# A change to a kernel

A Trainium2 kernel in raw Bass for eight cores. Each change is traced through the code before it is run; then its result is given, and at the end why.

## The inputs

From the reference program:

~~~python
kernel_name = 'mk_decoder_preln_d2_seqx_r8_a4bdd4'
~~~

The reference program's inputs, by name, type and shape, before any split over the cores:

~~~text
x: float32 [128, 64, 128]
ctx_1024: float32 [128, 64, 128]
mask_BxSxS2_ff0: float32 [128, 64, 64]
L0_attn_Wq: float32 [128, 128]
L0_attn_bq: float32 [128]
L0_attn_Wk: float32 [128, 128]
L0_attn_bk: float32 [128]
L0_attn_Wv: float32 [128, 128]
L0_attn_bv: float32 [128]
L0_attn_Wo: float32 [128, 128]
L0_attn_bo: float32 [128]
L0_attn_phase: float32 [16, 3]
L0_attn_threshold: float32 []
L0_attn_temperature: float32 []
L0_ffn_gate_w: float32 [8, 128]
L0_ffn_gate_b: float32 [8]
L0_ffn_w1: float32 [8, 256, 128]
L0_ffn_b1: float32 [8, 256]
L0_ffn_w3: float32 [8, 256, 128]
L0_ffn_b3: float32 [8, 256]
L0_ffn_w2: float32 [8, 128, 128]
L0_ffn_b2: float32 [8, 128]
L0_ffn_sw1: float32 [256, 128]
L0_ffn_sb1: float32 [256]
L0_ffn_sw3: float32 [256, 128]
L0_ffn_sb3: float32 [256]
L0_ffn_sw2: float32 [128, 128]
L0_ffn_sb2: float32 [128]
L1_attn_basis_w: float32 [64, 128]
L1_attn_core: float32 [64, 64]
L1_attn_head_residual: float32 [16, 64, 64]
L1_attn_v_w: float32 [128, 128]
L1_attn_v_b: float32 [128]
L1_attn_o_w: float32 [128, 128]
L1_attn_o_b: float32 [128]
L1_xattn_ln_g: float32 [128]
L1_xattn_ln_b: float32 [128]
L1_xattn_cln_g: float32 [128]
L1_xattn_cln_b: float32 [128]
L1_xattn_Wq: float32 [128, 1024]
L1_xattn_Wkv: float32 [128, 128]
L1_xattn_Wout: float32 [1024, 128]
L1_xattn_W1: float32 [128, 1024]
L1_xattn_W2: float32 [512, 128]
L1_ffn_w12: float32 [8, 512, 128]
L1_ffn_w3: float32 [8, 128, 256]
L1_ffn_gate_w: float32 [8, 128]
~~~

## The kernel

This version passes the check below. Parts that the changes do not touch are left out, as marked.

~~~python
import math
from contextlib import ExitStack, contextmanager
import concourse.bass as bass
from concourse import mybir
F32 = mybir.dt.float32
F32R = mybir.dt.float32r
ALU = mybir.AluOpType
ACT = mybir.ActivationFunctionType
AX = mybir.AxisListType
CORES = 8
WHOLE_BATCH, S, D = 128, 64, 128
B = WHOLE_BATCH // CORES
TOK = B * S
P = 128
TILE = 2 * S
NT = TOK // TILE
ST = 512
JT = ST // TILE
H = 16
HD = D // H
HK = H * S
EPS = 1e-5
def wait(eng, sem, value):
    if value > 0:
        eng.wait_ge(sem, value)
def apart(eng, sem):
    eng.sem_inc(sem, 1)
def product_of_parts(pe, out, weights, moving):
    (w_high, w_low), (m_high, m_low) = weights, moving
    pe.matmul(out, w_high, m_high, start=True, stop=False)
    pe.matmul(out, w_high, m_low, start=False, stop=False)
    return pe.matmul(out, w_low, m_high, start=False, stop=True)
# ... lines 33 to 39 left out
        def sems(*parts):
            return [sem(part) for part in parts]
        def sb(part, shape, dtype=F32):
            return ctx.enter_context(nc.sbuf_tensor(f"{name}_{part}", shape, dtype))
# ... lines 44 to 54 left out
    def then(instruction, before=False):
# ... lines 56 to 62 left out
def at_ticks(eng, *stages):
    for tick in range(max(start + n for start, n, _ in stages)):
        for start, n, fn in stages:
            if 0 <= tick - start < n:
                fn(tick - start)
def each(ticks, fn, later=0):
    return [(tick + later, 1, lambda _, k=k: fn(k)) for k, tick in enumerate(ticks)]
def carve(memory, at, *shape):
    flat, names = memory[:, at:at + math.prod(shape)], "abcd"[:len(shape)]
    return flat if len(shape) == 1 else flat.rearrange(f"p ({' '.join(names)}) -> p {' '.join(names)}", **dict(zip(names[1:], shape[1:])))
def layer_norm(sb, sems, name, n, twice=False):
    stats, moments = sb(f"{name}_stats", [P, NT, 6]), sb(f"{name}_moments", [P, NT, 2])
    spread, rstd, shift = (sb(f"{name}_{x}", [P, NT]) for x in ("spread", "rstd", "shift"))
    power = sb(f"{name}_power", [P, n])
    stats_done, moments_done, inverting, shift_done, power_set, apart_dve, apart_pool = sems(*(
        f"{name}_{x}" for x in ("stats_done", "moments_done", "inverting", "shift_done", "power_set", "apart_dve", "apart_pool")))
# ... lines 79 to 93 left out
        start, then = chain_of(pool, inverting, STEPS, apart_pool)
# ... lines 95 to 107 left out
        start, then = chain_of(pool, inverting, STEPS, apart_pool)
# ... lines 109 to 129 left out
def first_layer(nc, io, kept, early):
    with phase(nc, "one") as (sb, ps, sem, sems, open_block):
        HP, W = H // 2, HD + 1
        E, EX, Y, R, RING, UP_RING = 8, 9, 10, 3, 5, 6
        LIMIT, ALPHA = 7.0, 1.702
# ... lines 135 to 140 left out
        x, q_all, vblock, scored, e, bias = kept.x, early.q_all, early.vblock, early.scored, early.e, early.bias
        down_memory = sb("down_memory", [P, EX * D])
        k_all, down = down_memory[:, 0:TOK], down_memory[:, :].rearrange("p (e d) -> p e d", d=D)
        top, inv = sb("top", [P, 2, H]), sb("inv", [P, 2, H])
        pt_memory = early.pt_memory
# ... lines 146 to 159 stand in the diff
        phases = tpms[:, 0:2 * HH].rearrange("p (n h) -> p n h", h=HH)
        quarters, of_query, of_key = tpms[:, 2 * HH:2 * HH + 2], tpms[:, 2 * HH + 2:2 * HH + 2 + S], tpms[:, 2 * HH + 2 + S:2 * HH + 2 + 2 * S]
# ... lines 162 to 167 left out
        crossed, xn, cwT = carve(r_memory, 0, 2, D), carve(r_memory, 2 * D, 2, D), carve(r_memory, ST, ST)
# ... lines 169 to 171 left out
        gate, gate_b = sb("gate", [P, E]), sb("gate_b", [P, E])
        up_b, down_b = sb("up_b", [P, EX, 4]), sb("down_b", [P, D])
        not_first = sb("not_first", [P, JT * E])
        xnT, xnT_high, xnT_low = kept.xnT, kept.xnT_high, kept.xnT_low
        LR = S
        basis, core, core_t = (kept.latent_w[:, n:n + w] for n, w in ((0, D), (D, LR), (D + LR, LR)))
        heads = kept.latent_w[:, D + 2 * LR:].rearrange("r (h s) -> r h s", s=LR)
        mx, total, share, above_n = (sb(n, [P, JT]) for n in ("mx", "total", "share", "above_n"))
        shifted, ex, score, biased, best, above, level, rank, picked = (
            sb(n, [P, JT, E]) for n in ("shifted", "ex", "score", "biased", "best", "above", "level", "rank", "picked"))
        cw = sb("cw", [P, NT, EX])
        bank = ps("bank", [P, 8, ST])
        S_BANK, PT_BANK, O_BANK, T_BANK, Q_BANK, K_BANK = 0, 2, 4, 5, 6, 7
        Y_BANK, R_BANK = Q_BANK, K_BANK
        H_BANK, EXPERT_BANK, FRONT_BANK, C_BANK = 0, 5, 7, O_BANK
# ... lines 187 to 196 left out
        step, angles_done, sines, cleared = sems("step", "angles_done", "sines", "cleared")
        warm_set, warmed, bound_ready, factors_ready, mask_done, bias_ready, xn_dve = sems(
            "warm_set", "warmed", "bound_ready", "factors_ready", "mask_done", "bias_ready", "xn_dve")
        xn_ready, t_done, xnT_ready, q_done, q_ready, k_done, k_ready, v_done, values_dve, values_act, spread_dve, spread_act, \
            spread_pool, bias_scaled = sems(
                "xn_ready", "t_done", "xnT_ready", "q_done", "q_ready", "k_done", "k_ready", "v_done", "values_dve",
                "values_act", "spread_dve", "spread_act", "spread_pool", "bias_scaled")
        s_done, added_bias, topped, shifted_ready, e_ready, pt_done, pt_ready, o_done, inverted, out_ready = sems(
            "s_done", "added_bias", "topped", "shifted_ready", "e_ready", "pt_done", "pt_ready", "o_done", "inverted", "out_ready")
        wide_ready, brow_done, brow_ready, rows_biased, squared, r_ready, r_done, rT_ready, ao_done, aoT_ready, y_done, x1_ready, \
            crossed_ready, multiplied, x2_ready = sems(
                "wide_ready", "brow_done", "brow_ready", "rows_biased", "squared", "r_ready", "r_done", "rT_ready", "ao_done",
                "aoT_ready", "y_done", "x1_ready", "crossed_ready", "multiplied", "x2_ready")
# ... lines 210 to 222 stand in the diff
        BIASED, LAST = 7, 2
        ROUTE, EXP_INPUT, PICKED = 12, 2, 7
        BY_VECTOR = range(2, JT)
        scale = HD ** -0.5
        BODY, LATER, ADD_LATER = 11, 3, 4
        LOGITS = (BODY, BODY + 5)
# ... lines 229 to 236 stand in the diff
        wide = lambda t: t[:, :, None].broadcast_to([P, JT, E])
        late = lambda tick, fn: ((tick, JT + 1, fn), (tick + JT + 2, NT - JT - 1, lambda k: fn(JT + 1 + k)))
        def values_of(s, c):
            copy = slice(c * S, (c + 1) * S)
            products = bank[copy, PT_BANK:PT_BANK + 2, :].rearrange("p b (t g c d) -> p (b t) g c d", g=HP, c=2, d=HD)[:, :, :, c, :]
            return vblock[copy, s * B // 2:(s + 1) * B // 2, :, c * W:c * W + HD], products
        def output_of(m):
            s, ei = divmod(m, EX)
            return s * Y + ei + (ei >= BIASED)
# ... lines 246 to 253 left out
        def latent_part(part, hf):
            return part[:, hf * HP // 2:(hf + 1) * HP // 2, :].rearrange("p g c -> p (g c)")
        @block.sync
        def _(sp):
            rows = io["x"].rearrange("p (t d) -> p t d", d=D)
            sp.dma_start(tpms[:, :], io["tpms"][:, :]).then_inc(tpms_in, 16)
# ... lines 260 to 265 stand in the diff
                             (gate_b[:, :], io["gate0_b"].partition_broadcast(P)), (up_b[:, :, :], io["up0_b"][:, :, :]),
                             (down_b[0:EX, :], io["down0_b"][:, :])):
                sp.dma_start(dst, src).then_inc(moe_in, 16)
            for g in range(EX // R):
                if g >= UP_RING // R:
                    sp.wait_ge(up_low_ready, (g + 1) * R - UP_RING)
                at = g * R % UP_RING
                sp.dma_start(up[:, at:at + R, :, :], io["up0"][:, g * R:(g + 1) * R, :, :]).then_inc(up_in[g], 16)
            for spread in (spread_dve, spread_act, spread_pool):
# ... lines 275 to 282 stand in the diff
            cross_set_up(pool)
# ... lines 284 to 287 left out
            for c in range(2):
# ... lines 289 to 295 stand in the diff
                s = step // 2
                pool.wait_ge(k_ready, s + 1)
                apart(pool, apart_pool)
                for h in BY_POOL[step]:
                    last = pool.tensor_scalar(kblock[:, h, half(s)], k_all[:, half(s)], head_mask[:, h:h + 1], 0.0, ALU.mult, ALU.add)
                last.then_inc(spread_pool, 1)
            def shift(i):
                pool.wait_ge(topped, i + 1)
                apart(pool, apart_pool)
                pool.tensor_tensor(by_head(scored[:, i % 2, :]), by_head(scored[:, i % 2, :]),
                                   top[:, i % 2, :, None].broadcast_to([P, H, S]), ALU.subtract).then_inc(shifted_ready, 1)
            def bias_rows(s):
# ... lines 308 to 315 left out
                pool.tensor_tensor(rows, rows, brow[:, None, :].broadcast_to([P, JT, D]), ALU.add).then_inc(rows_biased, 1)
            def part_rows(i):
                pool.wait_ge(front_high, i + 1)
                apart(pool, apart_pool)
                pool.wait_ge(front_ready, i + 1)
# ... lines 321 to 335 stand in the diff
                    apart(pool, apart_pool)
# ... lines 337 to 345 stand in the diff
                 lambda: pool.tensor_tensor(sums[:, 0:2, :], sums[:, 0:2, :], sums[:, 2:4, :], ALU.add),
                 lambda: pool.tensor_tensor(mean, sums[:, 0, :], sums[:, 1, :], ALU.add)),
# ... lines 348 to 360 stand in the diff
                    step_of().then_inc(latent_step, 1)
# ... lines 362 to 368 stand in the diff
        @block.tensor
        def _(pe):
            def mask_sums():
                pe.wait_ge(factors_ready, 1)
                for hf in range(2):
                    for c in range(2):
                        rows = slice(hf * S, hf * S + TERMS)
# ... lines 376 to 386 left out
            def project(s):
                pe.wait_ge(xnT_ready, s + 1)
                wait(pe, k_ready, s)
                pe.matmul(bank[:, K_BANK, :], wk, xnT0[:, s, :], start=True, stop=True).then_inc(k_done, 1)
                wait(pe, q_ready, s)
                pe.matmul(bank[:, Q_BANK, :], wq, xnT0[:, s, :], start=True, stop=True).then_inc(q_done, 1)
                wait(pe, values_dve, s)
                wait(pe, values_act, s)
                for b in range(B // 2):
                    for c in range(2):
                        last = pe.matmul(bank[c * S:(c + 1) * S, PT_BANK + b // 4, b % 4 * P:(b % 4 + 1) * P],
                                         xnT0[:, s, b * S:(b + 1) * S], wv, start=True, stop=True, tile_position=(0, c * S))
                last.then_inc(v_done, 1)
            def scores(i):
# ... lines 401 to 464 left out
            def gate_logits(s):
                pe.wait_ge(front_ready, (s + 1) * JT)
                pe.wait_ge(moe_in, 5 * 16)
                pe.wait_ge(out_ready, NT)
                wait(pe, c_ready, s)
                for j in range(JT):
                    t = s * JT + j
                    last = pe.matmul(bank[:, C_BANK, j * E:(j + 1) * E], xnT[:, tile(t)], gate[:, :], start=True, stop=True)
                last.then_inc(logits_done, 1)
            def turn_mix(s):
# ... lines 475 to 478 left out
            def hidden_products(m):
# ... lines 480 to 493 left out
            def outputs(m):
                for n in outputs_with(m):
# ... lines 496 to 500 left out
                    wait(pe, weighed_ready, n - 1)
                    if y == EX:
                        pe.wait_ge(c_ready, s + 1)
                    else:
                        pe.wait_ge(hidden_ready, m + 1)
                    for j in range(JT):
                        at = slice(j * P, (j + 1) * P)
                        if y == EX:
                            last = pe.matmul(bank[:, EXPERT_BANK + n % 2, at], cwT[0:EX, at], down_b[0:EX, :], start=True, stop=True)
                        else:
# ... lines 511 to 521 stand in the diff
                for j in range(JT):
                    last = pe.transpose(bank[:, NEXT_BANK, j * P:(j + 1) * P], kept.xn[:, j, :], ident)
                last.then_inc(next_done, 1)
            def ask(n):
                if n == 0:
                    pe.wait_ge(next_low, 1)
                    pe.wait_ge(first_ready, 4 * EX)
                    pe.wait_ge(product_ready, 4 * EX)
                if n >= 4:
                    pe.wait_ge((ask_act, ask_dve)[n % 2], (n - 4) // 2 + 1)
                product_of_parts(pe, bank[:, H_BANK + n % 4, :], (kept.w_high[:, n, :], kept.w_low[:, n, :]),
                                 (xnT_high[:, half(0)], xnT_low[:, half(0)])).then_inc(ask_done, 1)
            mask_sums()
            pe.wait_ge(project_in, 16)
# ... lines 536 to 545 stand in the diff
        def _(dve):
            count = [0]
# ... lines 548 to 551 left out
            row = lambda t: x[:, t, :]
# ... lines 553 to 580 left out
            def values(s):
                dve.wait_ge(cleared, 2)
                dve.wait_ge(v_done, s + 1)
                into, products = values_of(s, 0)
                dve.tensor_copy(into, products).then_inc(values_dve, 1)
            def spread_keys(step):
                s = step // 2
                dve.wait_ge(k_ready, s + 1)
                for h in BY_DVE[step]:
                    last = dve.tensor_scalar(kblock[:, h, half(s)], k_all[:, half(s)], head_mask[:, h:h + 1], None, ALU.mult)
                last.then_inc(spread_dve, 1)
# ... lines 592 to 611 left out
            def part_up(ei):
                dve.wait_ge(up_high_ready, ei + 1)
                dve.tensor_tensor(up_low[:, ei], up[:, ei % UP_RING], up_high[:, ei].bitcast(F32), ALU.subtract).then_inc(up_low_ready, 1)
# ... lines 615 to 620 left out
            def cross(i):
# ... lines 622 to 630 left out
            def route_scores(s):
                start_chain(s)
                dve.wait_ge(moe_in, 5 * 16)
                logits = bank[:, C_BANK, 0:JT * E].rearrange("p (j e) -> p j e", e=E)
                dve.wait_ge(logits_done, s + 1)
                then_route(dve.tensor_reduce(mx[:, :], logits, axis=AX.X, op=ALU.max))
                then_route(dve.tensor_tensor(shifted[:, :, :], logits, wide(mx), ALU.subtract))
            def route_pick(s):
                start_chain(s, EXP_INPUT)
                dve.wait_ge(exped, s + 1)
                then_route(dve.tensor_reduce(total[:, :], ex[:, :, :], axis=AX.X, op=ALU.add))
                then_route(dve.reciprocal(share[:, :], total[:, :]))
                then_route(dve.tensor_tensor(score[:, :, :], ex[:, :, :], wide(share), ALU.mult))
                then_route(dve.tensor_tensor(biased[:, :, :], score[:, :, :], gate_b[:, None, :].broadcast_to([P, JT, E]), ALU.add),
                           before=True)
                for j in range(JT):
                    last = dve.max(best[:, j, :], biased[:, j, :])
                then_route(last)
            def route_mix(s):
# ... lines 650 to 656 left out
                then_route(dve.tensor_tensor(rank[:, :, :], rank[:, :, :], wide(above_n), ALU.add))
                then_route(dve.scalar_tensor_tensor(out=level[:, :, :], in0=rank[:, :, :], scalar=2.0, in1=level[:, :, :],
# ... lines 659 to 665 stand in the diff
                    dve.wait_ge(first_ready, 2 * m + hf + 1)
                    dve.wait_ge(h_done, 4 * m + 2 * hf + 2)
                    wait(dve, hidden_ready, m - R + 1)
# ... lines 669 to 711 stand in the diff
                rows = x[:, JT:NT, :]
                dve.tensor_tensor(rows, weighed[:, n % RING], rows, ALU.add).then_inc(added, 1)
            def queries_next(n):
                dve.wait_ge(ask_done, n + 1)
                dve.tensor_copy(kept.qT[:, n * ST:(n + 1) * ST], bank[:, H_BANK + n % 4, :]).then_inc(ask_dve, 1)
# ... lines 717 to 726 left out
            dve.tensor_scalar(bqs[:, :], bq, scale, None, ALU.mult).then_inc(bias_scaled, 1)
            dve.wait_ge(x_in[1], 16)
            norm_measure(dve, row, 1)
            keys(0)
            spread_keys(0)
            spread_keys(1)
# ... lines 733 to 747 stand in the diff
            row = lambda t: x[:, t, :]
            def normalise(s):
                norm_apply(act, lambda t: xn0[:, t, :], row, s, xn_ready, of=range(JT) if s else range(BY_VECTOR.start))
# ... lines 751 to 753 left out
            def normalise_front(i):
                wait(act, front_done, i - 1)
                expert_apply(act, lambda t: xn[:, t % 2, :], row, i, rows_ready)
            def evacuate_rows(s):
                act.wait_ge(t_done, s + 1)
                act.activation(xnT0[:, s, :], bank[:, T_BANK, :], ACT.Copy).then_inc(xnT_ready, 1)
# ... lines 760 to 766 left out
            def values(s):
                act.wait_ge(cleared, 2)
                act.wait_ge(v_done, s + 1)
                into, products = values_of(s, 1)
                act.activation(into, products, ACT.Copy).then_inc(values_act, 1)
            def spread_keys(step):
                s = step // 2
                act.wait_ge(k_ready, s + 1)
                for h in BY_ACT[step]:
                    last = act.activation(kblock[:, h, half(s)], k_all[:, half(s)], ACT.Copy, scale=head_mask[:, h:h + 1])
                last.then_inc(spread_act, 1)
# ... lines 778 to 799 left out
            def evacuate_outputs(i):
                act.wait_ge(ao_done, i + 1)
                act.activation(aoT[:, tile(i)], bank[:, T_BANK, i % JT * P:(i % JT + 1) * P], ACT.Copy).then_inc(aoT_ready, 1)
            def front(i):
                act.wait_ge(front_done, i + 1)
                turned = bank[:, FRONT_BANK, i % JT * P:(i % JT + 1) * P]
                act.activation(xnT_high[:, tile(i)], turned, ACT.Copy).then_inc(front_high, 1)
                act.activation(xnT[:, tile(i)], turned, ACT.Copy).then_inc(front_ready, 1)
            def part_up(ei):
                act.wait_ge(up_in[ei // R], 16)
                act.activation(up_high[:, ei].rearrange("p b f -> p (b f)"), up[:, ei % UP_RING].rearrange("p b f -> p (b f)"), ACT.Copy)\
                    .then_inc(up_high_ready, 1)
            def route_exponentials(s):
                act.wait_ge(route, s * ROUTE + EXP_INPUT)
                act.activation(ex[:, :, :], shifted[:, :, :], ACT.Exp).then_inc(exped, 1)
# ... lines 815 to 824 stand in the diff
                for hf in range(2):
                    act.wait_ge(h_done, 4 * m + 2 * hf + 1)
                    wait(act, product_ready, 2 * (m - R) + hf + 1)
# ... lines 828 to 854 stand in the diff
            act.wait_ge(warm_set, 1)
            act.activation(warm[:, :], warm[:, :], ACT.Sin).then_inc(warmed, 1)
# ... lines 857 to 862 left out
            normalise(1)
            mask_logarithms()
            queries(0)
            spread_keys(0)
# ... lines 867 to 879 stand in the diff
        RING, UP_RING, UP_GROUP = 3, 4, 2
        x, xn, xnT, xnT_high, xnT_low = kept.x, kept.xn, kept.xnT, kept.xnT_high, kept.xnT_low
        ident, basis_t, wv, wo, wkv, bo, bv, gain, offset, cgain, coffset = (
            kept.weights[:, sum(SECOND_W[:n]):sum(SECOND_W[:n + 1])] for n in range(len(SECOND_W)))
        bv_wide, brow, warm = sb("bv_wide", [P, P]), sb("brow", [P, D]), sb("warm", [P, 1])
        w_high, w_low = kept.w_high, kept.w_low
        query_memory = kept.qT
        qT = carve(query_memory, 0, 2, HP, ST)
        first, hidden = carve(query_memory, 0, RING, 2, ST), carve(query_memory, RING * 2 * ST, RING, 2, ST)
        scored, e = (sb(n, [P, 2, HK]) for n in ("scored", "e"))
        top, total, inv = (sb(n, [P, 2, H]) for n in ("top", "total", "inv"))
        with ExitStack() as latent_only:
            early = lambda part, shape: latent_only.enter_context(nc.sbuf_tensor(f"two_{part}", shape, F32))
# ... lines 893 to 898 left out
        key_memory = sb("key_memory", [P, 2 * TOK])
        kblockx, down = carve(key_memory, 0, 2, TOK), carve(key_memory, 0, E, 2, D)
        v_high, v_low = (sb(n, [P, B, 2 * KV], F32R) for n in ("v_high", "v_low"))
        mask, wout = kept.mask, sb("wout", [P, HP, D])
# ... lines 903 to 908 left out
        feed, gated = carve(feed_memory, 0, C, ST), carve(feed_memory, C * ST, 2, ST)
        gate, not_first = sb("gate", [P, E]), sb("not_first", [P, JT * E])
        above_n, both = sb("above_n", [P, JT]), sb("both", [P, JT, 1])
        shifted, ex, biased, best, above, level, rank, picked = (
            sb(n, [P, JT, E]) for n in ("shifted", "ex", "biased", "best", "above", "level", "rank", "picked"))
        cw = sb("cw", [P, NT, E])
        bank = ps("bank", [P, 8, ST])
        two_banks = lambda at: bank[:, at:at + 2, :].rearrange("p b t -> p (b t)")
        S_BANK, PT_BANK, O_BANK, T_BANK, CONTEXT_BANK, YX_BANK, FRONT_BANK = 0, 2, 4, 5, 6, 6, 7
        FEED_BANKS, DOWN_BANK, H_BANK, EXPERT_BANK, LOGIT_BANK = (2, 4, 2, 4, 0, 0, 0, 0), (4, 0), 0, 4, (5, 6)
# ... lines 919 to 937 left out
        cn_ready, c_done, c_ready, kx_done, kx_act, kx_dve, vx_done, vx_high, vx_low = sems(
            "cn_ready", "c_done", "c_ready", "kx_done", "kx_act", "kx_dve", "vx_done", "vx_high", "vx_low")
# ... lines 940 to 951 left out
        apart_pool, apart_dve = sems("apart_pool", "apart_dve")
# ... lines 953 to 955 left out
        WIDE, BODY, LATER = 11, 22, 2
        ASK = (((2, range(0, 4)), (3, range(4, HP))), ((8, range(HP, HP + 2)), (9, range(HP + 2, HP + 4)), (10, range(HP + 4, 2 * HP))),
               ((14, range(2 * HP, 3 * HP)),))
        CONTEXT = (5, 8)
        FEED, DOWN = (11, 12, 13, 13, 19, 19, 20, 20), (14, 21)
        LOGITS = (BODY + 1, BODY + 5)
        MOE_SMALL = 2 * 16
        half = lambda s: slice(s * ST, (s + 1) * ST)
# ... lines 964 to 977 left out
        ASK_BANKS = (5, 6, 7, 5, 6, 7, 5, 6) + (0, 1, 0, 1, 2, 3, 0, 1) + (5, 6, 7, 5, 6, 7, 5, 6)
# ... lines 979 to 991 left out
        def asks(fn, chosen=slice(None), later=0):
            return [[(tick + later, 1, lambda _, steps=steps: [fn(n) for n in steps[chosen]]) for tick, steps in ticks] for ticks in ASK]
        def feeds(fn, steps=range(2 * C)):
# ... lines 995 to 1274 left out
            def gate_logits(s):
                pe.wait_ge(last_ready, (s + 1) * JT)
                pe.wait_ge(moe_in, MOE_SMALL)
                pe.wait_ge(*((oT_ready, NT) if s == 0 else (x6_ready, NT)))
                for j in range(JT):
                    last = pe.matmul(bank[:, LOGIT_BANK[s], j * E:(j + 1) * E], xnT[:, tile(s * JT + j)], gate[:, :], start=True, stop=True)
                last.then_inc(logits_done, 1)
# ... lines 1282 to 1437 left out
            def part_up(ei):
                dve.wait_ge(up_high_ready, ei + 1)
                dve.tensor_tensor(up_low[:, ei], up[:, ei % UP_RING], up_high[:, ei].bitcast(F32), ALU.subtract).then_inc(up_low_ready, 1)
            start_chain, then_route = chain_of(dve, route, ROUTE, apart_dve)
            def route_scores(s):
                start_chain(s)
                dve.wait_ge(moe_in, MOE_SMALL)
                dve.wait_ge(logits_done, s + 1)
                logits = bank[:, LOGIT_BANK[s], 0:JT * E].rearrange("p (j e) -> p j e", e=E)
                then_route(dve.tensor_copy(biased[:, :, :], logits), before=True)
                for j in range(JT):
                    last = dve.max(best[:, j, :], biased[:, j, :])
                then_route(last)
                then_route(dve.tensor_tensor(both[:, :, :], best[:, :, 0:1], best[:, :, 1:2], ALU.add))
                then_route(dve.scalar_tensor_tensor(out=shifted[:, :, :], in0=biased[:, :, :], scalar=2.0,
                                                    in1=both[:, :, :].broadcast_to([P, JT, E]), op0=ALU.mult, op1=ALU.subtract))
# ... lines 1454 to 1502 left out
        def _(act):
# ... lines 1504 to 1576 left out
            def tangents(n):
                act.wait_ge(feed_done, 2 * n + 1)
                wait(act, feed_ready, n - 1)
                act.activation(gated[:, n % 2, :], bank[:, FEED_BANKS[n], :], ACT.Tanh, scale=0.5).then_inc(tangents_ready, 1)
# ... lines 1581 to 1599 left out
            def part_up(ei):
                act.wait_ge(up_in[ei // UP_GROUP], 16)
                act.activation(up_high[:, ei].rearrange("p b f -> p (b f)"), up[:, ei % UP_RING].rearrange("p b f -> p (b f)"), ACT.Copy)\
                    .then_inc(up_high_ready, 1)
            def route_exponentials(s):
                act.wait_ge(route, s * ROUTE + EXP_INPUT)
                act.activation(ex[:, :, :], shifted[:, :, :], ACT.Tanh, scale=0.5).then_inc(exped, 1)
            def body(m):
# ... lines 1608 to 1625 left out
SECOND_W = (P, S, D, D, 2 * S, D, 1, 1, 1, 1, 1)
class Buffers:
    pass
def build(nc, io):
    io["stored_out"] = [nc.alloc_semaphore(name=f"out_stored{u}") for u in range(2)]
    with ExitStack() as whole:
        def keep(part, shape, dtype=F32):
            return whole.enter_context(nc.sbuf_tensor(f"kept_{part}", shape, dtype))
# ... lines 1634 to 1639 stand in the diff
            early.q_all, early.vblock = take("q_all", [P, TOK]), take("vblock", [P, B, H // 2, 2 * (HD + 1)])
            early.scored, early.e, early.bias = take("scored", [P, 2, HK]), take("e", [P, 2, HK]), take("bias", [P, HK])
# ... lines 1642 to 1649 stand in the diff
    import numpy as np
    f = np.float32
    token = np.arange(TILE) % S
    turn = np.arange(S) / S * (2.0 * math.pi)
# ... lines 1654 to 1663 left out
    which = np.full((S, 2), -1)
# ... lines 1665 to 1671 left out
    return {
# ... lines 1673 to 1676 left out
        "causal": np.tile(np.where(seen, 0.0, -1e30).astype(f), (1, H)),
# ... lines 1678 to 1680 left out
SPLIT_AXIS = {"x": 0, "ctx": 0, "ctxT": 1, "mask": 0}
def by_partition(a):
    return a.reshape(CORES, NT, P, -1).transpose(0, 2, 1, 3).reshape(CORES * P, -1)
# ... lines 1684 to 1690 stand in the diff
    c = constants()
    return {
        **{n: c[n] for n in ("causal", "decay", "not_first")},
        "project_w": np.concatenate([c["ident"], g("L0_attn_Wq"), g("L0_attn_Wk"), g("L0_attn_Wv"), g("L0_attn_Wo"),
# ... lines 1695 to 1723 left out
def kernel(**inputs):
# ... lines 1725 to 1728 left out
    arrays, io = [{} for _ in range(CORES)], {}
    for name, a in layouts({k: np.asarray(v) for k, v in inputs.items()}).items():
        axis = SPLIT_AXIS.get(name)
        parts = [a] * CORES if axis is None else np.split(a, CORES, axis)
        for core in range(CORES):
            arrays[core][f"in_{name}"] = np.ascontiguousarray(parts[core])
        io[name] = nc.dram_tensor(f"in_{name}", parts[0].shape, mybir.dt.from_np(a.dtype), kind="ExternalInput").ap()
    io["out"] = nc.dram_tensor("out", (P, NT * D), F32, kind="ExternalOutput").ap()
# ... lines 1737 to 1739 left out
~~~

## The check

Each version is built for the chip and then run in the instruction-level simulator with its race detector on. The run must end, and the outputs must be finite and agree with the reference within bounds. A version can fail by a data race, a semaphore race, a deadlock, NaN or inf, wrong values, a read of memory that it has not written, or a refusal by the build. The simulator fills memory that was never written with NaN and refuses most reads of bytes that still belong to an earlier tile.

## Change 1, to the kernel above

~~~diff
--- before.py
+++ after.py
@@ -146,14 +146,13 @@
         pt = pt_memory[:, :].rearrange("p (u k) -> p u k", k=HK)
         xn0 = pt_memory[:, 0:TOK].rearrange("p (t d) -> p t d", d=D)
         xnT0 = pt_memory[:, TOK:2 * TOK].rearrange("p (s t) -> p s t", t=ST)
-        key_memory = sb("key_memory", [P, (7 * R + RING) * ST])
+        key_memory = sb("key_memory", [P, (6 * R + RING) * ST])
         kblock = key_memory[:, 0:HP * TOK].rearrange("p (h t) -> p h t", t=TOK)
         first = carve(key_memory, 0, R, 2, ST)
         prod = carve(key_memory, 2 * R * ST, R, 2, ST)
-        tanh = carve(key_memory, 4 * R * ST, R, ST)
-        gated = carve(key_memory, 5 * R * ST, R, ST)
-        hidden = carve(key_memory, 6 * R * ST, R, ST)
-        weighed = carve(key_memory, 7 * R * ST, RING, JT, D)
+        gated = carve(key_memory, 4 * R * ST, R, ST)
+        hidden = carve(key_memory, 5 * R * ST, R, ST)
+        weighed = carve(key_memory, 6 * R * ST, RING, JT, D)
         factors = carve(early.angle_memory, 0, HH, S)
         ao, aoT = carve(early.angle_memory, 0, NT, D), carve(early.angle_memory, TOK, TOK)
         tpms = sb("tpms", [P, 2 * HH + 2 + 2 * S])
@@ -210,13 +209,12 @@
         rows_ready, front_done, front_high, front_ready, front_low, logits_done, route, exped, cw_set, cw_ready, c_done, c_ready = sems(
             "rows_ready", "front_done", "front_high", "front_ready", "front_low", "logits_done", "route", "exped", "cw_set",
             "cw_ready", "c_done", "c_ready")
-        up_high_ready, up_low_ready, h_done, first_ready, product_ready, gate_clamped, linear_clamped, tanh_ready, linear_ready, \
-            gated_ready, hidden_ready, expert_done, weighed_ready, added = sems(
+        up_high_ready, up_low_ready, h_done, first_ready, product_ready, gate_clamped, linear_clamped, gated_ready, hidden_ready, expert_done, weighed_ready, added = sems(
                 "up_high_ready", "up_low_ready", "h_done", "first_ready", "product_ready", "gate_clamped", "linear_clamped",
-                "tanh_ready", "linear_ready", "gated_ready", "hidden_ready", "expert_done", "weighed_ready", "added")
-        next_in, latent_step, latent_done, w_high_ready, w_low_ready, next_ready, next_done, next_high, next_rows, next_low, \
+                "gated_ready", "hidden_ready", "expert_done", "weighed_ready", "added")
+        next_in, latent_in, latent_step, latent_done, w_high_ready, w_low_ready, next_ready, next_done, next_high, next_rows, next_low, \
             ask_done, ask_act, ask_dve = sems(
-                "next_in", "latent_step", "latent_done", "w_high_ready", "w_low_ready", "next_ready", "next_done", "next_high",
+                "next_in", "latent_in", "latent_step", "latent_done", "w_high_ready", "w_low_ready", "next_ready", "next_done", "next_high",
                 "next_rows", "next_low", "ask_done", "ask_act", "ask_dve")
         apart_pool, apart_dve = sems("apart_pool", "apart_dve")
         block = open_block()
@@ -229,8 +227,8 @@
         MIX = (BODY + 4, BODY + EX + 4)
         BY_DVE, BY_ACT, BY_POOL = (range(0, 2), range(2, 3), range(0, 2), range(2, 3)), \
             (range(3, 4), range(4, 5), range(3, 4), range(4, 5)), (range(5, 6), range(6, HP), range(5, 6), range(6, HP))
-        COMBINE, LATENT, NEXT, ASK = BODY + 3, BODY + 9, BODY + EX + ADD_LATER, BODY + 2 * EX
-        NEXT_BANK, LATENT_STEPS = FRONT_BANK, 11
+        COMBINE, LATENT, NEXT, ASK = 2, BODY + 9, BODY + EX + ADD_LATER, BODY + 2 * EX
+        NEXT_BANK, LATENT_STEPS = FRONT_BANK, 8
         half = lambda s: slice(s * ST, (s + 1) * ST)
         tile = lambda i: slice(i * TILE, (i + 1) * TILE)
         by_head = lambda t: t.rearrange("p (h k) -> p h k", k=S)
@@ -260,6 +258,7 @@
             sp.dma_start(x[:, 0:JT, :], rows[:, 0:JT, :]).then_inc(x_in[0], 16)
             sp.dma_start(project_w[:, :], io["project_w"][:, :]).then_inc(project_in, 16)
             sp.dma_start(x[:, JT:NT, :], rows[:, JT:NT, :]).then_inc(x_in[1], 16)
+            sp.dma_start(kept.latent_w[:, :], io["latent_w"][:, :]).then_inc(latent_in, 16)
             for dst, src in ((r_memory[:, :], io["ctxT"][:, :]), (decay[:, :], io["decay"][:, :])):
                 sp.dma_start(dst, src).then_inc(ctx_in, 16)
             for dst, src in ((gate[:, :], io["gate0_T"][:, :]), (not_first[:, :], io["not_first"][:, :]),
@@ -275,8 +274,7 @@
                 sp.wait_ge(spread, 4)
             sp.dma_start(down, io["down0"][:, :, :]).then_inc(down_in, 16)
             attention_used(sp)
-            for dst, src in ((kept.latent_w[:, :], io["latent_w"][:, :]), (kept.weights[:, :], io["second_w"][:, :])):
-                sp.dma_start(dst, src).then_inc(next_in, 16)
+            sp.dma_start(kept.weights[:, :], io["second_w"][:, :]).then_inc(next_in, 16)
         @block.gpsimd
         def _(pool):
             norm_set_up(pool)
@@ -289,7 +287,7 @@
                 last = pool.memset(vblock[c * S:(c + 1) * S, :, :, c * W + HD:c * W + W], 1.0)
             last.then_inc(cleared, 1)
             pool.wait_ge(cleared, 2)
-            pool.memset(cw[:, :, E:E + 1], 1.0).then_inc(cw_set, 1)
+            pool.memset(cw[:, :, 0:1], 1 / ALPHA).then_inc(cw_set, 1)
             norm_invert_first(pool)
             norm_invert(pool, 1)
             def spread_keys(step):
@@ -321,15 +319,6 @@
                 apart(pool, apart_pool)
                 pool.tensor_tensor(xnT_low[:, tile(i)], xnT[:, tile(i)], xnT_high[:, tile(i)].bitcast(F32), ALU.subtract)\
                     .then_inc(front_low, 1)
-            def multiply(m):
-                pool.wait_ge(gated_ready, m + 1)
-                apart(pool, apart_pool)
-                pool.wait_ge(linear_ready, m + 1)
-                apart(pool, apart_pool)
-                if m >= R:
-                    pool.wait_ge(expert_done, output_of(m - R) + 1)
-                    apart(pool, apart_pool)
-                pool.tensor_tensor(hidden[:, m % R, :], gated[:, m % R, :], prod[:, m % R, 1, :], ALU.mult).then_inc(hidden_ready, 1)
             def add(m):
                 for n in outputs_with(m):
                     pool.wait_ge(weighed_ready, n + 1)
@@ -337,9 +326,8 @@
                     wait(pool, added, n)
                     rows = x[:, (n // Y) * JT:(n // Y + 1) * JT, :]
                     pool.tensor_tensor(rows, weighed[:, n % RING], rows, ALU.add).then_inc(added, 1)
-            sums = kept.xn[0:LR, 0:JT, :].rearrange("p t d -> p (t d)").rearrange("p (h s) -> p h s", s=LR)
+            sums = kept.sums[:, :].rearrange("p (h s) -> p h s", s=LR)
             mean, by_half = kept.mean[:, :], lambda hf: heads[:, hf * HP:(hf + 1) * HP, :]
-            add_core = lambda hf: pool.tensor_tensor(by_half(hf), by_half(hf), core[:, None, :].broadcast_to([LR, HP, LR]), ALU.add)
             COMBINED = (
                 (lambda: pool.tensor_tensor(sums, by_half(0), by_half(1), ALU.add),),
                 (lambda: pool.tensor_tensor(sums[:, 0:4, :], sums[:, 0:4, :], sums[:, 4:8, :], ALU.add),
@@ -348,13 +336,11 @@
                 (lambda: pool.tensor_tensor(core, core, core_t, ALU.add),
                  lambda: pool.tensor_scalar(core, core, 0.5, 0.0, ALU.mult, ALU.add),
                  lambda: pool.tensor_tensor(core, core, mean, ALU.subtract),
-                 lambda: pool.tensor_scalar(core, core, LR ** -0.5 / H, 0.0, ALU.mult, ALU.add)),
-                (lambda: pool.tensor_scalar(heads, heads, LR ** -0.5, 0.0, ALU.mult, ALU.add),),
-                (lambda: add_core(0),), (lambda: add_core(1),))
+                 lambda: pool.tensor_scalar(core, core, 1.0 / H, 0.0, ALU.mult, ALU.add)))
             def combine(k):
                 at = sum(len(steps) for steps in COMBINED[:k])
                 if k == 0:
-                    pool.wait_ge(next_in, 2 * 16)
+                    pool.wait_ge(latent_in, 16)
                 for n, step_of in enumerate(COMBINED[k]):
                     if at + n:
                         pool.wait_ge(latent_step, at + n)
@@ -362,7 +348,7 @@
             spread_keys(0)
             spread_keys(1)
             at_ticks(pool, (7 + JT - 1, 1, lambda _: part_rows(JT - 1)), (6, NT, lambda i: expert_invert(pool, i)),
-                     (1, 2, lambda k: spread_keys(2 + k)), (0, NT, shift), (BODY + 1, 2 * EX - 1, multiply),
+                     (1, 2, lambda k: spread_keys(2 + k)), (0, NT, shift),
                      (4, NT, lambda i: cross_invert(pool, i)), *late(7, lambda i: i == JT - 1 or part_rows(i)),
                      *each((3, 6), bias_rows), (BODY + ADD_LATER, 2 * EX - LAST, add), (NEXT, 2, lambda k: next_invert(pool, k)),
                      (COMBINE, len(COMBINED), combine))
@@ -511,11 +497,12 @@
                             last = pe.matmul(bank[:, EXPERT_BANK + n % 2, at], hidden[:, m % R, at], down[:, y, :], start=True, stop=True)
                     last.then_inc(expert_done, 1)
             def latent_products(hf):
-                pe.wait_ge(latent_step, LATENT_STEPS - 1 + hf)
+                pe.wait_ge(latent_step, LATENT_STEPS)
                 pe.wait_ge(front_high, NT)
                 pe.wait_ge(front_ready, NT)
                 wait(pe, w_low_ready, hf)
-                pe.matmul(bank[:, NEXT_BANK, :], basis, heads[:, hf * HP:(hf + 1) * HP, :], start=True, stop=True).then_inc(latent_done, 1)
+                pe.matmul(bank[:, NEXT_BANK, :], basis, heads[:, hf * HP:(hf + 1) * HP, :], start=True, stop=False)
+                pe.matmul(bank[:, NEXT_BANK, :], basis, core[:, None, :].broadcast_to([LR, HP, LR]), start=False, stop=True).then_inc(latent_done, 1)
             def turn_next(_):
                 pe.wait_ge(next_ready, 2)
                 pe.wait_ge(w_low_ready, 2)
@@ -536,10 +523,11 @@
             turn_rows(0)
             project(0)
             turn_rows(1)
-            at_ticks(pe, (0, NT, scores), (0, 1, lambda _: project(1)), (0, 1, bias_row), (BODY, 2 * EX, hidden_products),
+            at_ticks(pe, (0, NT, scores), (0, 1, lambda _: project(1)), (0, 1, bias_row), *each(LOGITS[:1], gate_logits),
+                     (BODY, 2 * EX, hidden_products),
                      (4, JT, turn_outputs), (2, NT, turn_weights), (4 + JT, JT, lambda k: turn_outputs(JT + k)),
                      (4, NT, project_outputs), (3, NT, weigh_values), *late(7, turn_front), (2, 2, turn_context),
-                     *each(LOGITS, gate_logits), *each(MIX, turn_mix), *each((LATENT, LATENT + 2), latent_products),
+                     *each(LOGITS[1:], lambda _: gate_logits(1)), *each(MIX, turn_mix), *each((LATENT, LATENT + 2), latent_products),
                      (NEXT + 3, 1, turn_next), (BODY + LATER, 2 * EX, outputs),
                      (ASK, 2, lambda k: [ask(HP // 2 * k + n) for n in range(HP // 2)]))
         @block.vector
@@ -659,7 +647,8 @@
                                                     op0=ALU.is_le, op1=ALU.mult))
                 then_route(dve.tensor_tensor(picked[:, :, :], above[:, :, :], level[:, :, :], ALU.add))
                 dve.wait_ge(cw_set, 1)
-                dve.tensor_tensor(cw[:, s * JT:(s + 1) * JT, 0:E], picked[:, :, :], score[:, :, :], ALU.mult).then_inc(cw_ready, 1)
+                dve.scalar_tensor_tensor(out=cw[:, s * JT:(s + 1) * JT, 1:EX], in0=picked[:, :, :], scalar=1 / ALPHA, in1=score[:, :, :],
+                                         op0=ALU.mult, op1=ALU.mult).then_inc(cw_ready, 1)
             def products(m):
                 ei = m % EX
                 for hf in range(2):
@@ -669,43 +658,30 @@
                     dve.scalar_tensor_tensor(
                         out=prod[:, m % R, hf, :], in0=bank[:, H_BANK + 2 * hf + 1, :], scalar=up_b[:, ei, 2 * hf + 1:2 * hf + 2],
                         in1=first[:, m % R, hf, :], op0=ALU.add, op1=ALU.mult).then_inc(product_ready, 1)
+                dve.wait_ge(product_ready, 2 * m + 1)
+                dve.tensor_scalar(prod[:, m % R, 0, :], prod[:, m % R, 0, :], LIMIT, None, ALU.min).then_inc(gate_clamped, 1)
                 dve.wait_ge(product_ready, 2 * m + 2)
-                dve.tensor_scalar(prod[:, m % R, 0, :], prod[:, m % R, 0, :], LIMIT, None, ALU.min).then_inc(gate_clamped, 1)
                 dve.tensor_scalar(prod[:, m % R, 1, :], prod[:, m % R, 1, :], LIMIT, -LIMIT, ALU.min, ALU.max).then_inc(linear_clamped, 1)
                 if m:
-                    gate(m - 1)
-            def gate(m):
-                dve.wait_ge(tanh_ready, m + 1)
-                wait(dve, hidden_ready, m - R + 1)
-                dve.scalar_tensor_tensor(out=gated[:, m % R, :], in0=tanh[:, m % R, :], scalar=1.0, in1=prod[:, m % R, 0, :],
-                                         op0=ALU.add, op1=ALU.mult).then_inc(gated_ready, 1)
-            def latent_high(hf):
-                dve.wait_ge(latent_done, hf + 1)
-                dve.tensor_copy(latent_part(kept.w_high, hf), bank[:, NEXT_BANK, :]).then_inc(w_high_ready, 1)
+                    multiply(m - 1)
+            def multiply(m):
+                dve.wait_ge(gated_ready, m + 1)
+                dve.wait_ge(linear_clamped, m + 1)
+                if m >= R:
+                    dve.wait_ge(expert_done, output_of(m - R) + 1)
+                dve.scalar_tensor_tensor(out=hidden[:, m % R, :], in0=prod[:, m % R, 1, :], scalar=1.0, in1=gated[:, m % R, :],
+                                         op0=ALU.add, op1=ALU.mult).then_inc(hidden_ready, 1)
             def latent_low(hf):
                 dve.wait_ge(w_high_ready, hf + 1)
-                dve.tensor_tensor(latent_part(kept.w_low, hf), bank[:, NEXT_BANK, :], latent_part(kept.w_high, hf).bitcast(F32), ALU.subtract)\
-                    .then_inc(w_low_ready, 1)
+                dve.scalar_tensor_tensor(out=latent_part(kept.w_low, hf), in0=bank[:, NEXT_BANK, :], scalar=LR ** -0.5,
+                                         in1=latent_part(kept.w_high, hf).bitcast(F32), op0=ALU.mult, op1=ALU.subtract).then_inc(w_low_ready, 1)
             def measure_next(k):
                 dve.wait_ge(added, Y)
                 next_measure(dve, row, k)
-            def normalise_next(k):
-                next_apply(dve, lambda t: kept.xn[:, t, :], row, k, next_ready, vector=True)
-            def evacuate_next(_):
-                dve.wait_ge(next_done, 1)
-                dve.wait_ge(h_done, 4 * EX)
-                dve.tensor_copy(xnT_high[:, half(0)], bank[:, NEXT_BANK, :]).then_inc(next_high, 1)
-                dve.tensor_copy(xnT[:, half(0)], bank[:, NEXT_BANK, :]).then_inc(next_rows, 1)
             def part_next(_):
+                dve.wait_ge(next_high, 1)
                 dve.wait_ge(next_rows, 1)
                 dve.tensor_tensor(xnT_low[:, half(0)], xnT[:, half(0)], xnT_high[:, half(0)].bitcast(F32), ALU.subtract).then_inc(next_low, 1)
-            def multiply_last(_):
-                m = 2 * EX - 1
-                dve.wait_ge(hidden_ready, m)
-                dve.wait_ge(linear_ready, m + 1)
-                dve.wait_ge(gated_ready, m + 1)
-                dve.wait_ge(expert_done, output_of(m - R) + 1)
-                dve.tensor_tensor(hidden[:, m % R, :], gated[:, m % R, :], prod[:, m % R, 1, :], ALU.mult).then_inc(hidden_ready, 1)
             def add_last(n):
                 dve.wait_ge(weighed_ready, n + 1)
                 dve.wait_ge(added, n)
@@ -733,15 +709,14 @@
             scale_mask()
             dve.tensor_copy(bv_wide[:, :], bv.broadcast_to([P, P])).then_inc(wide_ready, 1)
             values(0)
-            at_ticks(dve, (4, NT, normalise), (BODY, 2 * EX, products), (6, NT, cross), (0, NT, add_bias),
+            at_ticks(dve, (4, NT, normalise), *each(LOGITS[:1], route_scores), (BODY, 2 * EX, products), (6, NT, cross), (0, NT, add_bias),
                      (0, 1, lambda _: keys(1)), (1, 1, lambda _: values(1)),
                      (BODY - 3, 3, lambda k: [part_up(UP_RING * k // 3 + n) for n in range(UP_RING // 3)]), (4, NT, residual),
                      (2, 1, lambda _: [spread_keys(step) for step in (2, 3)]), (1, 1, bias_row), (0, 2, run_context),
-                     *each(LOGITS, route_scores), *each(LOGITS, route_pick, 2), *each(LOGITS, route_mix, 3),
-                     (BODY + 3, EX - UP_RING, lambda k: part_up(UP_RING + k)), *each((LATENT, LATENT + 2), latent_high),
-                     *each((LATENT, LATENT + 2), latent_low, 1), (NEXT, 2, measure_next), (NEXT + 1, 2, normalise_next),
-                     (NEXT + 3, 1, evacuate_next), (NEXT + 3, 1, part_next), (ASK, 1, lambda _: gate(2 * EX - 1)),
-                     (ASK, 1, multiply_last), (ASK, 2, lambda k: [queries_next(HP // 2 * k + n) for n in (1, 3)]),
+                     *each(LOGITS[1:], lambda _: route_scores(1)), *each(LOGITS[:1], route_pick), *each(LOGITS[:1], route_mix, 1),
+                     *each(LOGITS[1:], lambda _: route_pick(1), 2), *each(LOGITS[1:], lambda _: route_mix(1), 3),
+                     (BODY + 3, EX - UP_RING, lambda k: part_up(UP_RING + k)), *each((LATENT, LATENT + 2), latent_low, 1),
+                     (NEXT, 2, measure_next), (NEXT + 3, 1, part_next), (ASK, 1, lambda _: multiply(2 * EX - 1)), (ASK, 2, lambda k: [queries_next(HP // 2 * k + n) for n in (1, 3)]),
                      (ASK + 1, LAST, lambda k: add_last(2 * Y - LAST + k)))
         @block.scalar
         def _(act):
@@ -815,10 +790,7 @@
             def evacuate_mix(s):
                 act.wait_ge(c_done, s + 1)
                 wait(act, expert_done, (s - 1) * Y + BIASED + 1)
-                act.activation(cwT[0:EX, :], bank[0:EX, C_BANK, :], ACT.Copy).then_inc(c_ready, 1)
-            def shift_linear(m):
-                act.wait_ge(linear_clamped, m + 1)
-                act.activation(prod[:, m % R, 1, :], prod[:, m % R, 1, :], ACT.Copy, bias=0.5, scale=0.5).then_inc(linear_ready, 1)
+                act.activation(cwT[0:EX, :], bank[0:EX, C_BANK, :], ACT.Copy, scale=ALPHA).then_inc(c_ready, 1)
             def body(m):
                 ei = m % EX
                 act.wait_ge(moe_in, 5 * 16)
@@ -828,27 +800,36 @@
                     act.activation(first[:, m % R, hf, :], bank[:, H_BANK + 2 * hf, :], ACT.Identity,
                                    bias=up_b[:, ei, 2 * hf:2 * hf + 1]).then_inc(first_ready, 1)
                 if m:
-                    tangents(m - 1)
-                    shift_linear(m - 1)
-            def tangents(m):
+                    gate(m - 1)
+            def gate(m):
                 act.wait_ge(gate_clamped, m + 1)
-                wait(act, gated_ready, m - R + 1)
-                act.activation(tanh[:, m % R, :], prod[:, m % R, 0, :], ACT.Tanh, scale=ALPHA / 2).then_inc(tanh_ready, 1)
+                wait(act, hidden_ready, m - R + 1)
+                act.activation(gated[:, m % R, :], prod[:, m % R, 0, :], ACT.Silu, scale=ALPHA).then_inc(gated_ready, 1)
             def weigh(m):
                 for n in outputs_with(m):
                     s, y = expert_of(n)
                     act.wait_ge(expert_done, n + 1)
-                    if n % Y == 0:
+                    if y == 1:
                         act.wait_ge(cw_ready, s + 1)
                     wait(act, added, n + 1 - RING)
                     product = bank[:, EXPERT_BANK + n % 2, :].rearrange("p (j d) -> p j d", d=D)
-                    if y == EX:
-                        last = act.activation(weighed[:, n % RING], product, ACT.Copy)
+                    if y in (0, EX):
+                        last = act.activation(weighed[:, n % RING], product, ACT.Copy, scale=1.0 if y else 1 / ALPHA)
                     else:
                         for j in range(JT):
                             last = act.activation(weighed[:, n % RING, j, :], product[:, j, :], ACT.Copy,
                                                   scale=cw[:, s * JT + j, y:y + 1])
                     last.then_inc(weighed_ready, 1)
+            def latent_high(hf):
+                act.wait_ge(latent_done, hf + 1)
+                act.activation(latent_part(kept.w_high, hf), bank[:, NEXT_BANK, :], ACT.Copy, scale=LR ** -0.5).then_inc(w_high_ready, 1)
+            def normalise_next(k):
+                next_apply(act, lambda t: kept.xn[:, t, :], row, k, next_ready)
+            def evacuate_next(_):
+                act.wait_ge(next_done, 1)
+                act.wait_ge(h_done, 4 * EX)
+                act.activation(xnT_high[:, half(0)], bank[:, NEXT_BANK, :], ACT.Copy).then_inc(next_high, 1)
+                act.activation(xnT[:, half(0)], bank[:, NEXT_BANK, :], ACT.Copy).then_inc(next_rows, 1)
             def queries_next(n):
                 act.wait_ge(ask_done, n + 1)
                 act.activation(kept.qT[:, n * ST:(n + 1) * ST], bank[:, H_BANK + n % 4, :], ACT.Copy).then_inc(ask_act, 1)
@@ -867,13 +848,14 @@
             evacuate_rows(1)
             spread_keys(1)
             values(0)
-            at_ticks(act, (BODY, 2 * EX, body), (ASK, 1, lambda _: [fn(2 * EX - 1) for fn in (tangents, shift_linear)]),
+            at_ticks(act, *each(LOGITS[:1], route_exponentials), (BODY, 2 * EX, body), (ASK, 1, lambda _: gate(2 * EX - 1)),
                      (0, 1, lambda _: queries(1)), (1, 1, lambda _: values(1)), (1, NT - 1, exponentials),
                      (4, NT, evacuate_outputs), (2, NT, evacuate_weights), (NT, 1, lambda _: exponentials(NT - 1)),
                      (1, 2, lambda k: spread_keys(2 + k)), (0, 2, square_context), (2, 2, evacuate_context), *late(7, front),
                      (3, UP_RING, part_up), (BODY + 1, EX - UP_RING, lambda k: part_up(UP_RING + k)), (5, NT, normalise_cross),
-                     *late(6, normalise_front), *each(LOGITS, route_exponentials, 1), *each(MIX, evacuate_mix),
-                     (BODY + LATER, 2 * EX, weigh), (ASK, 2, lambda k: [queries_next(HP // 2 * k + n) for n in (0, 2)]))
+                     *late(6, normalise_front), *each(LOGITS[1:], lambda _: route_exponentials(1), 1), *each(MIX, evacuate_mix),
+                     (BODY + LATER, 2 * EX, weigh), *each((LATENT, LATENT + 2), latent_high), (NEXT + 1, 2, normalise_next),
+                     (NEXT + 3, 1, evacuate_next), (ASK, 2, lambda k: [queries_next(HP // 2 * k + n) for n in (0, 2)]))
 def second_layer(nc, io, kept):
     with phase(nc, "two") as (sb, ps, sem, sems, open_block):
         HP, W, KV, C, E = H // 2, HD + 1, 64, 4, 8
@@ -1634,6 +1616,7 @@
         kept, early = Buffers(), Buffers()
         kept.x, kept.xnT = keep("x", [P, NT, D]), keep("xnT", [P, TOK])
         kept.xnT_high, kept.xnT_low = (keep(n, [P, TOK], F32R) for n in ("xnT_high", "xnT_low"))
+        kept.latent_w, kept.mean, kept.sums = (keep(n, [S, w]) for n, w in (("latent_w", D + 2 * S + H * S), ("mean", S), ("sums", H * S // 2)))
         with ExitStack() as attention:
             def take(part, shape):
                 return attention.enter_context(nc.sbuf_tensor(f"early_{part}", shape, F32))
@@ -1642,8 +1625,8 @@
             early.pt_memory, early.angle_memory = take("pt_memory", [P, 2 * HK]), take("angle_memory", [P, 2 * TOK])
         kept.qT, kept.xn = keep("qT", [P, 2 * H // 2 * ST]), keep("xn", [P, NT, D])
         kept.w_high, kept.w_low = (keep(n, [P, H // 2, P], F32R) for n in ("w_high", "w_low"))
-        kept.weights, kept.latent_w, kept.mean = keep("weights", [P, sum(SECOND_W)]), keep("latent_w", [S, D + 2 * S + H * S]), keep("mean", [S, S])
-        kept.mask = keep("mask", [P, NT, S])
+        kept.weights = keep("weights", [P, sum(SECOND_W)])
+        kept.mask, _ = keep("mask", [P, NT, S]), keep("rest_of_attention", [P, S])
         first_layer(nc, io, kept, early)
         second_layer(nc, io, kept)
 def constants():
@@ -1684,7 +1667,7 @@
 def layouts(x):
     import numpy as np
     col = lambda a: a.reshape(-1, 1)
-    both = lambda routed, shared: np.concatenate([g(routed), g(shared)[None]], 0)
+    both = lambda routed, shared: np.concatenate([g(shared)[None], g(routed)], 0)
     w13 = lambda *n: both(*n).reshape(9, P, 2, D).transpose(3, 0, 2, 1)
     b13 = lambda *n: both(*n).reshape(9, P, 2).transpose(1, 0, 2)
     g = lambda n: x[n]
~~~

### Trace

1. The hunks in order.
- `key_memory` shrinks from (7R+RING)·ST to (6R+RING)·ST. `tanh` goes; `gated`, `hidden` and `weighed` move down.
- Semaphores `tanh_ready` and `linear_ready` go; `latent_in` is new.
- `COMBINE` becomes 2 and `LATENT_STEPS` 8.
- SP loads `latent_w` early on `latent_in`; only `kept.weights` stays on `next_in`.
- Pool: column 0 of `cw` is 1/ALPHA, `multiply` goes, sums use `kept.sums`, and `combine` waits `latent_in`.
- PE: `latent_products` uses two accumulating matmuls, and `gate_logits(0)` moves earlier in its tick.
- DVE: `cw` is written in columns 1:EX, it takes `multiply`, and it loses `latent_high`, `normalise_next` and `evacuate_next`.
- ACT: Silu replaces tanh, `shift_linear` goes, and three functions arrive.
- `build` moves `latent_w`, `mean` and `sums`, and adds a pad. `layouts` puts the shared expert first.

2. Arithmetic of the gate. The old value was (tanh(αg/2)+1)·g·(0.5+0.5l), which is g·σ(αg)·(1+l). The new `gated` is Silu(αg) = αg·σ(αg), and `hidden` is (l+1)·gated, so it is α times the old one. Routed outputs are scaled by picked·score/α and the shared one by `1 / ALPHA`. The bias path reads `cwT` copied with `scale=ALPHA`, giving 1 in row 0 and picked·score in rows 1 to 8. With `both` now shared-first, rows match. `cw[..., 1:EX]` is 8 wide, as is `picked`. The values agree.

3. Key memory. R=3, RING=5, ST=512. In floats: `first` 0–3072, `prod` 3072–6144, `gated` 6144–7680, `hidden` 7680–9216, `weighed` 9216–11776. `kblock` covers 0–8192, so `hidden` now overlaps it. Can DVE write `hidden` before `scores` has read `kblock`? `multiply(0)` follows `products(0)`, which waited `h_done`. The skill page on TensorE says matmuls start and complete in program order, so `scores` is over.

4. Slot reuse. For m=3, ACT `gate(3)` waits `hidden_ready` 1, after DVE read gated slot 0. DVE `products(3)` waits `hidden_ready` 1 before overwriting prod slot 0; that implies `gated_ready` and both clamps. `multiply(3)` waits `expert_done` output_of(0)+1 = 1. For m=17 it waits output_of(14)+1 = 9+1... corrected: output_of(14) is s=1, ei=5, so 10+5=15, and the wait is 16. PE issues outputs(14) at BODY+17, before the DVE needs it at BODY+18. The same-engine reads have their waits on `product_ready` and `linear_clamped`.

5. Does the new order at tick BODY=11 close a cycle? DVE runs `normalise(7)`, then `route_scores(0)`, which waits `logits_done` 1. PE `gate_logits(0)` needs `front_ready` 4 (ACT tick 10) and `out_ready` 8 (DVE `normalise(7)`, issued just before). ACT `route_exponentials(0)` waits route 2 from that DVE chain, then `body(0)` supplies `first_ready` for `products(0)`. No edge points back. `route_pick(0)` waits `exped` 1, already issued by ACT ahead of `body(0)`. `route_mix(0)` at 12 precedes weigh(1) at 15, where y==1 waits `cw_ready` 1.

6. Latent path. The steps are 1+3+4 = 8, which equals `LATENT_STEPS`. The matmuls form basisᵀ·heads + basisᵀ·core, with core scaled 1/H. ACT scales by 64^-0.5 = 0.125, and DVE subtracts from the same product, so `w_low` is the exact remainder. `core[:, None, :].broadcast_to([LR, HP, LR])` is 512 moving columns into one bank, start then stop. Bank 7 is rewritten after `w_low_ready` 1, which follows `w_high_ready` 1, so both readers are done.

7. Moved ACT work. PE turn_next at BODY+16 waits `next_ready` 2, issued by ACT at BODY+14 and 15. DVE measures at BODY+13 and 14, and Pool inverts in those ticks. `evacuate_next` waits `h_done` 36, and `part_next` waits its two semaphores. Whether `next_apply` on ACT finds a shift prepared lies in lines left out. The Silu function is in the ScalarE list.

8. Overlay of attention memory. Early tensors total 1024+2304+2048+2048+1024+2048+2048 = 12544 floats. The kept tensors over them now total 8192+1024+1024+1024+709+512+64 = 12549. The pad keeps the attention area covered, so phase-one tensors do not fall into it. `latent_w` stands outside, so its early DMA touches no attention buffer. `kept.mask` now lies over `aoT`; its load is not printed. Phase two grows by 576 floats, and its total cannot be formed.

9. The waits that went with changed lines. Before, SP issued two DMAs on `next_in`: `latent_w` and `weights`. The visible waiter was `if k == 0: pool.wait_ge(next_in, 2 * 16)`, which proved both had landed. Now that line reads `pool.wait_ge(latent_in, 16)`, and `sp.dma_start(kept.weights[:, :], ...).then_inc(next_in, 16)` is the last SP line. Who waits `next_in`? No printed line does.

10. Could an unprinted line wait for it? Such a line would be unchanged: a wait for 32 would now never be met, since only 16 arrives. A wait for 16 could, in the earlier version, be met by a mix of increments from both DMAs. Neither gives a sound order now, except a helper that drains DMAs at the end of `phase`, whose body is left out.

11. Who reads the bytes? `second_layer` slices `ident`, `basis_t`, `wv`, `wo` and others from `kept.weights`. The DMA page says the ordering an author has is the completion semaphore; engines idling at a phase end do not show that a DMA has landed. The transfer is 128 partitions × 2836 B, issued after attention, and nothing printed joins it to those reads. It would normally land long before, so values would be right in time, but nothing orders the write with the read. Phase one's semaphore `next_in` is likewise left with an increment nobody awaits when the phase ends.

12. Weighing. Arithmetic, slots, schedule and overlay close. The fault left is the lost wait on `next_in`: the `kept.weights` DMA against second-layer reads should be reported as a data race. A clear or reuse of `next_in` at the phase boundary is the next candidate, and a pass remains possible if the unseen `phase` helper covers outstanding DMAs. The forecast is a data race.

Verdict before the run: it fails with a data race (chance of passing: 35 in 100).

### Result

The version failed with a semaphore race.

~~~text
SemaphoreRace: Pool (I-2575) clears semaphore 214:one_next_in from 16 to 0 but is not ordered after these increments of it, which may then land after it:
  SP (I-77) (incremented it to 16)
~~~

## Trying a fix

Step 11 found it: `one_next_in` holds the 16 from SP's `kept.weights` DMA (I-77), and Pool's clear (I-2575) follows no wait for them. SP should wait for 16 after issuing that DMA, before the phase ends.

~~~diff
--- before.py
+++ after.py
@@ -276,4 +276,5 @@
             attention_used(sp)
             sp.dma_start(kept.weights[:, :], io["second_w"][:, :]).then_inc(next_in, 16)
+            sp.wait_ge(next_in, 16)
         @block.gpsimd
         def _(pool):
~~~

The wait counts exactly the one increment of 16. SP then likely joins the other engines at the end of the block, which puts the DMA before Pool's clear and before the second layer's reads. No SP work follows, so no cycle arises. The remaining risk is a fault in the second layer that this stop hid, such as the load of `kept.mask` at its new place. A pass is likely. Chance of passing: 86 in 100.

The patched version passed the check.

The pass confirms that a wait for 16 on SP, after its last DMA, orders the increments before the clear. It cures the fault and keeps the whole change; the patched version was not run on a chip. SP now stays until `kept.weights` has landed, and whatever joins SP at the end of the phase stays with it. The join of engines that carries this order to Pool was a guess at left-out lines. Pool's last line, after its `at_ticks`, is another place for the wait.

## Why change 1 failed

The rule that decides is that every earlier increment of a semaphore must be ordered before its clear. Issuing this DMA does not order its increments, which land as its engines finish. The DMA page of the Trainium skill says that only the full 16 means the data has landed, so the wait covers the bytes too. Before the change, `pool.wait_ge(next_in, 2 * 16)` in `combine(0)` gave this order.

On a chip a late increment could survive the clear, and the second layer could read weights not yet landed. Nothing printed prevents either, though the DMA has the long expert phase in which to finish.

The trace in hindsight. Steps 9 to 11 found the right place. Step 10 has one false remark: "Neither gives a sound order now" does not hold for a wait for 16. Only the `kept.weights` DMA still increments `next_in`, so such a wait is met only by that DMA in full, and the repair is such a wait. Step 12 then ranked the reads of `kept.weights` first and called the clear "the next candidate", without comparing which would be met first.

The printed code argued the other way. `next_in` is made by phase one's `sems(...)`, inside `with phase(nc, "one")`, while `second_layer` is called only after `first_layer` returns. In the order of the code, the semaphore's life therefore most likely ends before any second-layer read, though the helper that ends it is not printed.

The message does not report the data hazard of step 11. The patched version waits for that DMA on SP; how SP is joined to Pool and to the second layer's readers at the phase boundary is in lines left out. The pass bears out that it is. The sums of step 8 and the 2836 B of step 11 hold.

To carry over. When a change moves one DMA of a shared semaphore to a new semaphore, list the waiters of the old one again: if DMAs still increment it and nothing orders those increments before its clear, the clear races with them.
